# A change to a kernel

A Trainium2 kernel in Tile for eight cores. Each change is traced through the code before it is run; then its result is given, and at the end why.

## The reference

~~~python
import numpy as np
import jax
import jax.numpy as jnp
def _softmax(x, axis=-1):
    return jax.nn.softmax(x, axis=axis)
def _gelu(x):
    return jax.nn.gelu(x, approximate=True)
def _silu(x):
    return jax.nn.silu(x)
def _sigmoid(x):
    return jax.nn.sigmoid(x)
def _layernorm(x, axis=-1, eps=1e-05):
    m = jnp.mean(x, axis=axis, keepdims=True)
    v = jnp.var(x, axis=axis, keepdims=True)
    return (x - m) / jnp.sqrt(v + eps)
def _scatter_add(tgt, idx, src, axis=0):
    return tgt.at[idx].add(src)
def _segment_sum(src, seg, n):
    return jax.ops.segment_sum(src, seg, n)
kernel_name = 'mk_cond_resid_d1_seqx_r4_a0b8fd'
def setup_float32(seed: int=0):
    np.random.seed(seed)
    _w = jnp.asarray
    def _rec_inputs():
        import jax
        import jax.numpy as jnp
        _rk = jax.random.key(0)
        x = -0.000125 + 0.9999 * jax.random.normal(jax.random.fold_in(_rk, 1), (32, 256, 256), jnp.float32)
        _lenS = 256 - jax.random.randint(jax.random.fold_in(_rk, 7), (32,), 0, max(1, 256 // 4) + 1, jnp.int32)
        _lenS2 = 256 - jax.random.randint(jax.random.fold_in(_rk, 8), (32,), 0, max(1, 256 // 4) + 1, jnp.int32)
        cond_1024 = -0.00493535 + 1.00056 * jax.random.normal(jax.random.fold_in(_rk, 11), (32, 256), jnp.float32)
        return (x, cond_1024)
    x, cond_1024 = _rec_inputs()
    def _L0_cond_setup():
        import jax, jax.numpy as jnp
        import numpy as np
        import math
        N, T, D, H = (64, 128, 256, 256)
        key = jax.random.key(0)
        k1, k2, k3, k4 = jax.random.split(key, 4)
        x = jax.random.normal(k1, (N, T, D), dtype=jnp.float32)
        h0 = jax.random.normal(k2, (N, H), dtype=jnp.float32)
        Wx = jax.random.normal(k3, (D, 4 * H), dtype=jnp.float32) / math.sqrt(D)
        Wh = jax.random.normal(k4, (H, 4 * H), dtype=jnp.float32) / math.sqrt(H)
        b = jnp.zeros((4 * H,), dtype=jnp.float32)
        return {'x': x, 'h0': h0, 'Wx': Wx, 'Wh': Wh, 'b': b}
    _L0_cond_all = _L0_cond_setup()
    _L0_cond_in = {k: v for k, v in _L0_cond_all.items() if k in ('Wx', 'Wh', 'b')}
    del _L0_cond_all
    return {'x': x, 'cond_1024': cond_1024, 'L0_cond_Wx': _L0_cond_in['Wx'], 'L0_cond_Wh': _L0_cond_in['Wh'], 'L0_cond_b': _L0_cond_in['b']}
def reference_float32(x, cond_1024, L0_cond_Wx, L0_cond_Wh, L0_cond_b):
    import jax
    import jax.numpy as jnp
    def _L0_cond_ref(x, h0, Wx, Wh, b):
        import jax, jax.numpy as jnp
        import numpy as np
        import math
        N, T, D, H = (64, 128, 256, 256)
        Hdim = h0.shape[1]
        xW = jnp.einsum('ntd,dg->ntg', x, Wx) + b
        def step(carry, xw_t):
            prev_h, prev_c = carry
            a = xw_t + prev_h @ Wh
            i = jax.nn.sigmoid(a[:, :Hdim])
            f = jax.nn.sigmoid(a[:, Hdim:2 * Hdim])
            o = jax.nn.sigmoid(a[:, 2 * Hdim:3 * Hdim])
            g = jnp.tanh(a[:, 3 * Hdim:])
            next_c = f * prev_c + i * g
            next_h = o * jnp.tanh(next_c)
            return ((next_h, next_c), next_h)
        c0 = jnp.zeros_like(h0)
        _, hs = jax.lax.scan(step, (h0, c0), jnp.swapaxes(xW, 0, 1))
        return jnp.swapaxes(hs, 0, 1)
    x = x + _L0_cond_ref(x, cond_1024, L0_cond_Wx, L0_cond_Wh, L0_cond_b)
    return x
_drawn_inputs = setup_float32
def setup_float32(seed=0):
    import zlib
    import numpy as np
    out = dict(_drawn_inputs(seed))
    spreads = {'L0_cond_b': (0.0, 0.1)}
    factors = {'cond_1024': 4.679}
    for name, (base, spread) in spreads.items():
        noise = np.random.default_rng([zlib.crc32(name.encode()), seed]).standard_normal(out[name].shape)
        drawn = base * np.exp(spread * noise) if base else spread * noise
        out[name] = jnp.asarray(drawn.astype(out[name].dtype))
    for name, factor in factors.items():
        out[name] = (out[name] * factor).astype(out[name].dtype)
    return out
def setup_inputs():
    return {k: jnp.asarray(v).astype(jnp.bfloat16) for k, v in setup_float32(0).items()}
def reference(**inputs):
    out = reference_float32(**{k: v.astype(jnp.float32) for k, v in inputs.items()})
    return jax.tree.map(lambda v: v.astype(jnp.bfloat16), out)
~~~

## The kernel

This version passes the check below.

~~~python
from concourse import mybir
import concourse.bass as bass
from concourse.kernels.custom_comms.operand import get_peer_info
from concourse.libnrt import PhysicalAddress
from concourse.replica_groups import logical_to_physical_core_id
BF = mybir.dt.bfloat16
F32 = mybir.dt.float32
ACT = mybir.ActivationFunctionType
ALU = mybir.AluOpType
ENG = mybir.EngineType
AX = mybir.AxisListType
T = 256
S, L, W = 17, 14, 20
Q = T - S * L
K = W + L
R = 4
KA, KB = W - 1, K - 1
TOLC, TOLH = 2.0 ** -8, 2.0 ** -5
DIRECT = 3
ONE = 4
NBK = -(-W // L)
B = S + NBK
XP = R * B
XB = XP - R
HC = R * S
GC = 2 * S
def input_shard_spec():
    return {
        "x": (("core_a", "core_b", "hbm"), None, None),
        "cond_1024": (("core_a", "core_b", "hbm"), None),
    }
def jof(kk):
    return (kk - W) % L
def bof(kk):
    return (kk - W) // L + NBK
def sof(kk):
    return max(0, -((kk - W + Q) // L))
CH = {"i": 0, "f": 2, "o": 4, "g": 6}
def kernel(tc, ins, outs):
    nc = tc.nc
    x, cond = ins["x"], ins["cond_1024"]
    wx_d, wh_d, b_d = ins["L0_cond_Wx"], ins["L0_cond_Wh"], ins["L0_cond_b"]
    out = outs[0]
    mm = nc.tensor.matmul
    act = nc.scalar.activation
    tt = nc.vector.tensor_tensor
    with (
        tc.sbuf_pool(name="const", bufs=1) as const,
        tc.sbuf_pool(name="work", bufs=2) as work,
        tc.psum_pool(name="psum", bufs=1) as psum,
    ):
        xsb = const.tile([XP, L, 256], BF, name="xsb")
        wx = const.tile([128, 2, 1024], BF, name="wx")
        wh = const.tile([128, 2, 1024], BF, name="wh")
        bia = const.tile([128, 128], BF, name="bia")
        nc.vector.memset(bia[:], 0.0)
        h0 = const.tile([R, 256], BF, name="h0")
        xo2 = const.tile([4 * Q, 256], BF, name="xo2")
        jps = [jof(kk) for kk in range(L)]
        j0 = jps[0]
        jv = NBK * L - Q
        xblk = x[:, T - (S + NBK - 1) * L:T, :].rearrange("w (b j) d -> w b j d", j=L)
        def load_x(a, b):
            nc.sync.dma_start(out=xsb[0:XB, a:b], in_=xblk[:, :, a:b])
        load_x(j0, j0 + 4)
        wxv = wx_d[:, :].rearrange("(k p) g -> p k g", p=128)
        whv = wh_d[:, :].rearrange("(k p) g -> p k g", p=128)
        def load_w(dst, src, c, n):
            w = slice(CH[c] * 128, (CH[c] + n) * 128)
            nc.sync.dma_start(out=dst[:, :, w], in_=src[:, :, w])
        load_w(wx, wxv, "i", 2)
        load_w(wx, wxv, "o", 4)
        nc.sync.dma_start(out=bia[0:8], in_=b_d[:].rearrange("(m p) -> m p", p=128))
        load_w(wx, wxv, "f", 2)
        for n in "figo":
            load_w(wh, whv, n, 2)
        nc.sync.dma_start(out=h0[:], in_=cond[:, :])
        load_x(j0 + 4, L)
        if j0 > 0:
            load_x(0, j0)
        nc.sync.dma_start(out=xo2[:], in_=x[:, 0:Q, :])
        zz = const.tile([128, 384], BF, name="zz")
        nc.vector.memset(zz[:], 0.0)
        warm = const.tile([128, 1], F32, name="warm")
        act(warm[:], zz[:, 0:1], ACT.Sigmoid)
        idt = const.tile([128, 128], BF, name="idt")
        nc.vector.memset(idt[:], 0.0)
        sel = const.tile([128, 8, HC], BF, name="sel")
        nc.vector.memset(sel[:], 0.0)
        nc.gpsimd.affine_select(
            out=idt[:], in_=idt[:], compare_op=ALU.not_equal, fill=1.0, base=0, pattern=[[-1, 128]], channel_multiplier=1,
        )
        nc.gpsimd.affine_select(
            out=sel[:], in_=sel[:], compare_op=ALU.not_equal, fill=1.0, base=0,
            pattern=[[-1, 8], [0, HC]], channel_multiplier=1,
        )
        hB = [const.tile([128, 2, R, S], BF, name=f"hst{u}") for u in range(2)]
        cA = const.tile([128, 2, R, S], F32, name="cA")
        hS = const.tile([128, 2, R, S], BF, name="hS")
        cS = const.tile([128, 2, R, S], F32, name="cS")
        hX = const.tile([128, 2, R, Q], BF, name="hX")
        selx = const.tile([XB, R, S], BF, name="selx")
        one = const.tile([128, 1], BF, name="one")
        good = const.tile([128, 2], BF, name="good")
        goods = const.tile([128, 8, 2], BF, name="goods")
        thr = const.tile([128, 2], F32, name="thr")
        dev = const.tile([128, 2], F32, name="dev")
        flag = const.tile([1, 1], mybir.dt.int32, name="flag")
        xT = const.tile([128, L, 2, R, B], BF, name="xT")
        xwA = const.tile([128, L, 8, R, B], BF, name="xw")
        bT = const.tile([128, 8, 1, 1], F32, name="bT")
        pieces = [(HC, j, 2) for j in range(0, L - ONE, 2)] + [(HC, j, 1) for j in range(L - ONE, L)] + [(Q * R, 0, 1)]
        NP = len(pieces) - 1
        osb = [const.tile([m, n, 256], BF, name=f"osb{u}") for u, (m, j, n) in enumerate(pieces)]
        every = [const.tile([m, 8, n, 256], BF, name=f"every{u}") for u, (m, j, n) in enumerate(pieces[:NP])]
        land = [const.tile([128, 8, R, n * 256], BF, name=f"land{n}") for n in (1, 2)]
        used = [0, 0]
        stage = []
        for m, j, n in pieces:
            stage.append(land[n - 1][used[n - 1]:used[n - 1] + m // R])
            used[n - 1] += m // R
        nc.vector.memset(cA[:], 0.0)
        nc.vector.memset(one[:], 1.0)
        bank = {n: psum.tile([128, 512], F32, name=f"b{n}") for n in ("f0", "f1", "i0", "i1", "g", "o")}
        pb = [psum.tile([128, 512], F32, name=f"bp{b}") for b in range(2)]
        tb = bank["o"][:, 2 * HC:2 * HC + 2 * XP]
        def gall(n, kk, g):
            if kk == 0 and g == 1 and n in "go":
                b = bank[{"g": "f0", "o": "i1"}[n]]
            else:
                b = bank[f"{n}{g if kk >= DIRECT else 0}"] if n in "fi" else bank[n]
            return b[:, 0:2 * HC].rearrange("p (m r s) -> p m r s", m=2, r=R)
        def gv(g, n, kk):
            return gall(n, kk, g)[:, :, 2 * g:2 * g + 2, sg(kk)]
        def sg(kk):
            return slice(sof(kk), S)
        def xs(kk):
            return slice(sof(kk) + bof(kk), S + bof(kk))
        px = [b[:, 0:4 * XP].rearrange("p (m r b) -> p m r b", m=4, r=R) for b in pb]
        def bs(kk):
            return slice(0 if jof(kk) >= jv else 1, B)
        def prep_mm(kk, ms):
            for m in ms:
                b = m // 4
                for k in range(2):
                    mm(px[b][:, m % 4, :, bs(kk)], wx[:, k, m * 128:(m + 1) * 128], xT[:, jof(kk), k, :, bs(kk)], start=(k == 0), stop=(k == 1))
        def prep_ev(kk, b, eng=None):
            c = bs(kk)
            dst = xwA[:, jof(kk), 4 * b:4 * b + 4, :, c]
            bb = bT[:, 4 * b:4 * b + 4].broadcast_to([128, 4, R, c.stop - c.start])
            if (eng or "av"[b]) == "a":
                t = work.tile([128, 4, R, B], F32, name="pe0")
                nc.scalar.copy(t[:, :, :, c], px[b][:, :, :, c])
                nc.gpsimd.tensor_tensor(out=dst, in0=t[:, :, :, c], in1=bb, op=ALU.add)
            else:
                tt(out=dst, in0=px[b][:, :, :, c], in1=bb, op=ALU.add)
        def transp(j, pt):
            pv = pt.rearrange("p (k r b) -> p k r b", k=2, r=R)
            for k in range(2):
                xk = xsb[:, j, k * 128:(k + 1) * 128]
                if j >= jv:
                    mm(pv[:, k, :, 0], xk, idt[0:XP, XB:XP], start=True, stop=True)
                mm(pv[:, k, :, 1:B], xk[0:XB], idt[0:XB, 0:XB].rearrange("p (r b) -> p r b", r=R), start=True, stop=True)
        def transp_ev(j, pt, eng):
            a = slice(0 if j >= jv else 1, B)
            src, dst = pt.rearrange("p (q b) -> p q b", b=B)[:, :, a], xT[:, j].rearrange("p k r b -> p (k r) b")[:, :, a]
            if eng == "v":
                nc.vector.tensor_copy(dst, src)
            else:
                nc.scalar.copy(dst, src)
        def dummy(n, dst):
            mm(dst[:, 0:n], zz[:, 0:128], zz[:, 0:n], start=True, stop=True)
        def inj(g, kk, names):
            for n in names:
                mm(gv(g, n, kk), idt[:], xwA[:, jof(kk), CH[n]:CH[n] + 2, 2 * g:2 * g + 2, xs(kk)], start=True, stop=False)
        def inj2x(kk, n):
            c, dst = CH[n], gall(n, kk, 0)[:, :, :, sg(kk)]
            for m in range(2):
                for k in range(2):
                    mm(dst[:, m], wx[:, k, (c + m) * 128:(c + m + 1) * 128], xT[:, jof(kk), k, :, xs(kk)], start=(m == 0 and k == 0), stop=False)
        def inj2b(kk, n):
            c, dst = CH[n], gall(n, kk, 0)[:, :, :, sg(kk)]
            sv = sel[:, c:c + 2, 0:R * (S - sof(kk))].rearrange("p c (r s) -> p c r s", r=R)
            mm(dst, bia[:], sv, start=False, stop=(kk == 0))
        def inj1(g, n):
            c, dst = CH[n], gv(g, n, 0)
            for m in range(2):
                for k in range(2):
                    mm(dst[:, m], wx[:, k, (c + m) * 128:(c + m + 1) * 128], xT[:, j0, k, 2 * g:2 * g + 2, xs(0)], start=(m == 0 and k == 0), stop=False)
            mm(dst, bia[:], sel[:, c:c + 2, 0:2 * (S - sof(0))].rearrange("p c (r s) -> p c r s", r=2), start=False, stop=True)
        def inj2(kk, n):
            inj2x(kk, n)
            inj2b(kk, n)
        def hb(kk):
            return hS if kk == KA else hB[kk % 2]
        def cb(kk):
            return cS if kk == KA else cA
        def hmm(g, kk, n):
            if kk == 0:
                return
            dst = gv(g, n, kk)
            for m in range(2):
                for k in range(2):
                    c0 = (CH[n] + m) * 128
                    mm(dst[:, m], wh[:, k, c0:c0 + 128], hb(kk - 1)[:, k, 2 * g:2 * g + 2, sg(kk)], start=False, stop=(k == 1 and m == 1))
        def hmm2(kk, n):
            dst = gall(n, kk, 0)[:, :, :, sg(kk)]
            for m in range(2):
                for k in range(2):
                    c0 = (CH[n] + m) * 128
                    mm(dst[:, m], wh[:, k, c0:c0 + 128], hb(kk - 1)[:, k, :, sg(kk)], start=False, stop=(k == 1 and m == 1))
        tmp = [dict(), dict()]
        def gate(g, kk, n):
            t = tmp[g][n] = work.tile([128, 2, 2, S], BF if n == "o" else F32, name=f"s{n}{g}")
            act(t[:, :, :, sg(kk)], gv(g, n, kk), ACT.Tanh if n == "g" else ACT.Sigmoid)
        def tanhc(g, kk):
            t = tmp[g]["t"] = work.tile([128, 2, 2, S], BF, name=f"th{g}")
            act(t[:, :, :, sg(kk)], cb(kk)[:, :, 2 * g:2 * g + 2, sg(kk)], ACT.Tanh)
        def fc(g, kk):
            if kk == 0:
                return
            t = tmp[g]["fc"] = work.tile([128, 2, 2, S], F32, name=f"fc{g}")
            tt(out=t[:, :, :, sg(kk)], in0=tmp[g]["f"][:, :, :, sg(kk)], in1=cb(kk - 1)[:, :, 2 * g:2 * g + 2, sg(kk)], op=ALU.mult)
        def ig(g, kk):
            t = tmp[g]["ig"] = work.tile([128, 2, 2, S], F32, name=f"ig{g}")
            tt(out=t[:, :, :, sg(kk)] if kk > 0 else cb(0)[:, :, 2 * g:2 * g + 2, sg(0)], in0=tmp[g]["i"][:, :, :, sg(kk)], in1=tmp[g]["g"][:, :, :, sg(kk)], op=ALU.mult)
        def cadd(g, kk):
            if kk == 0:
                return
            tt(out=cb(kk)[:, :, 2 * g:2 * g + 2, sg(kk)], in0=tmp[g]["fc"][:, :, :, sg(kk)], in1=tmp[g]["ig"][:, :, :, sg(kk)], op=ALU.add)
        def hout(g, kk):
            tt(out=hb(kk)[:, :, 2 * g:2 * g + 2, sg(kk)], in0=tmp[g]["o"][:, :, :, sg(kk)], in1=tmp[g]["t"][:, :, :, sg(kk)], op=ALU.mult)
        def flat(a):
            return a.rearrange("p r s -> p (r s)")
        def out_x(kk):
            mm(pb[kk % 2][0:HC, 0:256], flat(selx[:]), xsb[0:XB, jof(kk)], start=True, stop=False)
        def out_mm(kk):
            for k in range(2):
                mm(pb[kk % 2][0:HC, k * 128:(k + 1) * 128], flat(hB[kk % 2][:, k]), idt[:], start=False, stop=(k == 1))
        def out_ev(kk):
            j = jof(kk)
            u = j // 2 if j < L - ONE else (L - ONE) // 2 + j - (L - ONE)
            dst, src = osb[u][:, j - pieces[u][1]], pb[kk % 2][0:HC]
            nc.scalar.copy(dst, src[:, 0:256])
            return u if j - pieces[u][1] == pieces[u][2] - 1 else None
        def out_first():
            mm(pb[1][0:Q * R, 0:256], idt[0:Q * R, 0:Q * R], xo2[:], start=True, stop=False)
            for k in range(2):
                mm(pb[1][0:Q * R, k * 128:(k + 1) * 128], flat(hX[:, k]), idt[:], start=False, stop=(k == 1))
        def scale():
            for n, (b, tol) in enumerate(((cS, TOLC), (hS, TOLH))):
                nc.vector.tensor_reduce(out=thr[:, n:n + 1], in_=b[:].rearrange("p a r s -> p (a r) s"), op=ALU.max, axis=AX.XY, apply_absolute_value=True)
                nc.gpsimd.tensor_scalar(out=thr[:, n:n + 1], in0=thr[:, n:n + 1], scalar1=tol, scalar2=None, op0=ALU.mult)
        def check():
            ds = [const.tile([128, 2 * R, S - 1], F32, name=f"d{n}") for n in range(2)]
            for d, a, b in zip(ds, (cA, hB[KB % 2]), (cS, hS)):
                a, b = (t[:].rearrange("p a r s -> p (a r) s") for t in (a, b))
                tt(out=d[:], in0=a[:, :, 0:S - 1], in1=b[:, :, 1:S], op=ALU.subtract)
            for n in range(2):
                nc.vector.tensor_reduce(out=dev[:, n:n + 1], in_=ds[n][:], op=ALU.max, axis=AX.XY, apply_absolute_value=True)
            tt(out=good[:], in0=thr[:], in1=dev[:], op=ALU.is_ge)
        ov = out[:, Q:T, :].rearrange("(R w) (s j) d -> w s R j d", R=8, j=L)
        def store(u):
            m, j, n = pieces[u]
            ev = every[u][:].rearrange("(w s) R n d -> w s R (n d)", w=R)
            for w in range(R):
                nc.sync.dma_start(out=ov[w, :, :, j:j + n].rearrange("s R n d -> s R (n d)"), in_=ev[w])
        def send(col, u, rank, to):
            m, o = pieces[u][0] // R, osb[u][:].rearrange("p n d -> p (n d)")
            bits = [1 << b for b in range(16) if to.peer_dma_mask >> b & 1]
            col.remote_dma_fused([
                bass.RemoteDMATransfer(
                    dma_engine_mask=sum(bits[w::R]), srcs=[bass.Src(o[w * m:(w + 1) * m])],
                    dsts=[bass.Dst(stage[u][:, rank, w], rid=to.peer_routing_id, pnc=to.peer_pid, write_sem=col.sems[u].sem)])
                for w in range(R)
            ])
        def store_stage(u):
            m, j, n = pieces[u]
            if u == NP:
                dst = out[:, 0:Q, :].rearrange("b t d -> t b d")
            else:
                dst = out[:, Q:T, :].rearrange("b (s j) d -> b s j d", j=L)[:, :, j:j + n].rearrange("b s j d -> s b (j d)")
            nc.sync.dma_start(out=dst, in_=stage[u][:].rearrange("s R w e -> s (R w) e"))
        with (
            tc.collective(replica_groups=[list(range(8))], shared_outs=[t[:] for t in land] + [goods[:]], sems=NP + 2) as col,
            tc.manual_schedule(engines={ENG.PE, ENG.Activation, ENG.DVE, ENG.Pool}),
        ):
            nc.gpsimd.dma_start(out=xsb[XB:XP, jv:L], in_=x[:, 0:L - jv, :])
            for u in range(2):
                nc.vector.memset(hB[u][:], 0.0)
            for i in range(19):
                dummy(128, bank["f1"])
            for n, (b, e) in enumerate(zip(("f0", "i1"), "va")):
                transp(jps[n], bank[b][:, 0:2 * XP])
                transp_ev(jps[n], bank[b][:, 0:2 * XP], e)
            for i in range(4):
                dummy(128, bank["f1"])
            tc2, tc3 = (b[:, 4 * XP:6 * XP] for b in pb)
            hp = pb[1][:, 6 * XP:6 * XP + 2 * R].rearrange("p (k r) -> p k r", k=2)
            inj2x(0, "i")
            for i in range(4):
                dummy(128, bank["f1"])
            inj2b(0, "i")
            for g in range(2):
                inj1(g, "g")
            for g in range(2):
                gate(g, 0, "i")
                gate(g, 0, "g")
            for g in range(2):
                ig(g, 0)
            for g in range(2):
                inj1(g, "o")
            mm(pb[1][:, 0:8], bia[:], idt[:, 0:8], start=True, stop=True)
            transp(jps[2], tc3)
            transp(jps[3], tc2)
            for g in range(2):
                tanhc(g, 0)
            for g in range(2):
                gate(g, 0, "o")
            nc.vector.tensor_copy(bT[:, :, 0, 0], pb[1][:, 0:8])
            transp_ev(jps[2], tc3, "v")
            transp_ev(jps[3], tc2, "a")
            for g in range(2):
                hout(g, 0)
            for kk in range(1, DIRECT):
                for n in "fig":
                    inj2(kk, n)
                for n in "fig":
                    hmm2(kk, n)
                for g in range(2):
                    for n in "fig":
                        gate(g, kk, n)
                fc(0, kk)
                ig(0, kk)
                fc(1, kk)
                cadd(0, kk)
                ig(1, kk)
                cadd(1, kk)
                inj2(kk, "o")
                hmm2(kk, "o")
                for g in range(2):
                    gate(g, kk, "o")
                prep_mm(kk + 2, range(8))
                if kk == W - Q - 1:
                    for k in range(2):
                        mm(hp[:, k], h0[:, k * 128:(k + 1) * 128], idt[:R, :R], start=True, stop=True)
                pt = tc3 if kk == DIRECT - 1 else tc2
                transp(jps[kk + 3], pt)
                if kk == DIRECT - 1:
                    transp(jps[kk + 4], tb)
                tanhc(0, kk)
                transp_ev(jps[kk + 3], pt, "a")
                tanhc(1, kk)
                for g in range(2):
                    hout(g, kk)
                if kk == W - Q - 1:
                    nc.scalar.copy(hB[kk % 2][:, :, :, 0], hp)
                if kk < DIRECT - 1:
                    prep_ev(kk + 2, 0)
                    prep_ev(kk + 2, 1)
            def gates(g, kk):
                early = "fig" if g == 0 else "fi"
                if g == 0:
                    inj(g, kk, early)
                for n in "fig":
                    if n not in early:
                        inj(g, kk, n)
                    hmm(g, kk, n)
                    gate(g, kk, n)
                inj(g, kk, "o")
                hmm(g, kk, "o")
            for kk in range(DIRECT, K):
                pk = kk + 2 if DIRECT <= kk + 2 < L + DIRECT else None
                ek = kk + 1 if DIRECT <= kk + 1 < L + DIRECT else None
                ok = kk - 1 if kk - 1 >= W else None
                gates(0, kk)
                if ek is not None and kk > DIRECT:
                    prep_ev(ek, 1)
                if kk > DIRECT:
                    hout(1, kk - 1)
                fc(0, kk)
                ig(0, kk)
                cadd(0, kk)
                gate(0, kk, "o")
                if kk == DIRECT:
                    prep_ev(ek, 0)
                    prep_ev(ek, 1)
                if W - Q < kk <= W:
                    nc.scalar.copy(hX[:, :, :, kk - 1 - W + Q], hb(kk - 1)[:, :, :, 0])
                inj(1, kk, "fi")
                if pk is not None:
                    prep_mm(pk, range(6, 8))
                if kk + 3 < L:
                    transp_ev(jps[kk + 3], tb, "a")
                gates(1, kk)
                if ok is not None:
                    out_x(ok)
                    out_mm(ok)
                elif kk == W:
                    out_first()
                elif pk is None:
                    dummy(384, pb[0])
                fc(1, kk)
                ig(1, kk)
                tanhc(0, kk)
                hout(0, kk)
                gate(1, kk, "o")
                if pk is not None:
                    prep_mm(pk, range(4))
                    prep_ev(pk, 0)
                    prep_mm(pk, range(4, 6))
                if kk + 4 < L:
                    transp(jps[kk + 4], tb)
                cadd(1, kk)
                if kk == L:
                    nc.gpsimd.tensor_copy(selx[:], idt[0:XB, 0:XB].rearrange("p (r b) -> p r b", r=R)[:, :, NBK - 1:B - 1])
                if ok is not None:
                    out_ev(ok)
                elif kk == W:
                    nc.scalar.copy(osb[NP][:, 0], pb[1][0:Q * R, 0:256])
                tanhc(1, kk)
                if kk == KA + 2:
                    scale()
            hout(1, K - 1)
            out_x(K - 1)
            out_mm(K - 1)
            out_ev(K - 1)
            check()
            order = [NP, *range(NP)]
            for arm in tc.SwitchCoreId([ENG.Pool, ENG.SP]):
                node, rank = arm.node_id_4, arm.logical % 8
                phys = [logical_to_physical_core_id(arm.logical - rank + r, node) for r in range(8)]
                chip = [PhysicalAddress.from_phys(p, node_id=node) for p in phys]
                to = [get_peer_info(pa, chip[0]) for pa in chip]
                for u in order:
                    send(col, u, rank, to[rank])
                if rank == 0:
                    for u in order:
                        col.wait_inc(col.sems[u], sum(bin(t.peer_dma_mask).count("1") for t in to), acquire=[stage[u]])
                        store_stage(u)
            n = col.remote_dma_broadcast_einops(goods[:], good[:], remote_sem=col.sems[-1], repeat="R p f -> S p R f")
            col.wait_inc(col.sems[-1], n, acquire=[goods[:]])
            mm(pb[K % 2][0:1, 0:16], one[:], goods[:].rearrange("p R f -> p (R f)"), start=True, stop=True)
            with nc.allow_low_precision("a count up to 2048"):
                nc.vector.tensor_reduce(out=flag[:], in_=pb[K % 2][0:1, 0:16], op=ALU.add, axis=AX.X)
        ngood = nc.values_load(flag[0:1, 0:1], min_val=0, max_val=2048, skip_runtime_bounds_check_because="sum of 2048 zeros and ones")
        with tc.If(ngood < 2048):
            hE = hB[(K - 1) % 2]
            xj = const.tile([128, 2, 8, R, S], BF, name="xj")
            xoj = const.tile([XB, 2, 256], BF, name="xoj")
            osF = const.tile([HC, L, 256], BF, name="osF")
            with tc.For_i(0, S):
                hN = work.tile([128, 2, R, S], BF, name="hN")
                cN = work.tile([128, 2, R, S], F32, name="cN")
                nc.vector.tensor_copy(hN[:], hE[:])
                nc.vector.tensor_copy(cN[:], cA[:])
                nc.vector.tensor_copy(hE[:, :, :, 0], hS[:, :, :, 0])
                nc.vector.tensor_copy(cA[:, :, :, 0], cS[:, :, :, 0])
                for a in range(2):
                    nc.vector.tensor_copy(hE[:, a, :, 1:S], hN[:, a, :, 0:S - 1])
                    nc.vector.tensor_copy(cA[:, a, :, 1:S], cN[:, a, :, 0:S - 1])
                with tc.For_i(0, L // 2) as p:
                    for u in range(2):
                        nc.vector.tensor_copy(xj[:, u], xwA[:, bass.ds(p * 2 + u, 1), :, :, NBK:B].rearrange("p o m r s -> p (o m) r s"))
                    nc.vector.tensor_copy(xoj[:], xsb[0:XB, bass.ds(p * 2, 2)])
                    for u in range(2):
                        kk = W + u
                        po = pb[u][0:HC]
                        mm(po[:, 0:256], flat(selx[:]), xoj[:, u], start=True, stop=False)
                        fF = work.tile([128, 2, R, S], F32, name="fF")
                        iF = work.tile([128, 2, R, S], F32, name="iF")
                        gF = work.tile([128, 2, R, S], F32, name="gF")
                        oF = work.tile([128, 2, R, S], BF, name="oF")
                        tF = work.tile([128, 2, R, S], BF, name="tF")
                        for n, dst in (("f", fF), ("i", iF), ("g", gF), ("o", oF)):
                            b = bank[n + "0" if n in "fi" else n][:, 0:2 * HC].rearrange("p (m r s) -> p m r s", m=2, r=R)
                            c = CH[n]
                            mm(b, idt[:], xj[:, u, c:c + 2], start=True, stop=False)
                            for m in range(2):
                                for k in range(2):
                                    mm(b[:, m], wh[:, k, (c + m) * 128:(c + m + 1) * 128], hB[(kk - 1) % 2][:, k], start=False, stop=(k == 1 and m == 1))
                            act(dst[:], b, ACT.Tanh if n == "g" else ACT.Sigmoid)
                        tt(out=fF[:], in0=fF[:], in1=cA[:], op=ALU.mult)
                        tt(out=iF[:], in0=iF[:], in1=gF[:], op=ALU.mult)
                        tt(out=cA[:], in0=fF[:], in1=iF[:], op=ALU.add)
                        act(tF[:], cA[:], ACT.Tanh)
                        tt(out=hB[kk % 2][:], in0=oF[:], in1=tF[:], op=ALU.mult)
                        for k in range(2):
                            mm(po[:, k * 128:(k + 1) * 128], flat(hB[kk % 2][:, k]), idt[:], start=False, stop=(k == 1))
                        nc.scalar.copy(osF[:, bass.ds(p * 2 + u, 1)].rearrange("p o d -> p (o d)"), po[:, 0:256])
            with tc.collective(replica_groups=[list(range(8))], shared_outs=[e[:] for e in every[:NP]], sems=1) as col:
                n = sum(
                    col.remote_dma_broadcast_einops(
                        every[u][:].rearrange("p R n d -> p R (n d)"), osF[:, j:j + n].rearrange("p n d -> p (n d)"),
                        remote_sem=col.sems[0], repeat="R p f -> S p R f")
                    for u, (m, j, n) in enumerate(pieces[:NP])
                )
                col.wait_inc(col.sems[0], n, acquire=[e[:] for e in every[:NP]])
            for u in range(NP):
                store(u)
~~~

## The check

Each version is built for the chip and then run in the instruction-level simulator with its race detector on. The run must end, and the outputs must be finite and agree with the reference within bounds. A version can fail by a data race, a semaphore race, a deadlock, NaN or inf, wrong values, a read of memory that it has not written, or a refusal by the build. The simulator fills memory that was never written with NaN and refuses most reads of bytes that still belong to an earlier tile. Tile gives a tile its slot at its first write; tiles of one tag take their slots in the order in which the code first writes them, while other ready work may be reordered; a deadlock over slots is found when the kernel is built.

## Change 1, to the kernel above

~~~diff
--- before.py
+++ after.py
@@ -123,7 +123,7 @@
         nc.vector.memset(one[:], 1.0)
         bank = {n: psum.tile([128, 512], F32, name=f"b{n}") for n in ("f0", "f1", "i0", "i1", "g", "o")}
         pb = [psum.tile([128, 512], F32, name=f"bp{b}") for b in range(2)]
-        tb = bank["o"][:, 2 * HC:2 * HC + 2 * XP]
+        tb = pb[1][:, 4 * XP:6 * XP]
         def gall(n, kk, g):
             if kk == 0 and g == 1 and n in "go":
                 b = bank[{"g": "f0", "o": "i1"}[n]]
@@ -388,7 +388,7 @@
                 if W - Q < kk <= W:
                     nc.scalar.copy(hX[:, :, :, kk - 1 - W + Q], hb(kk - 1)[:, :, :, 0])
                 inj(1, kk, "fi")
-                if pk is not None:
+                if pk is not None and kk > DIRECT:
                     prep_mm(pk, range(6, 8))
                 if kk + 3 < L:
                     transp_ev(jps[kk + 3], tb, "a")
@@ -408,7 +408,7 @@
                 if pk is not None:
                     prep_mm(pk, range(4))
                     prep_ev(pk, 0)
-                    prep_mm(pk, range(4, 6))
+                    prep_mm(pk, range(4, 6 if kk > DIRECT else 8))
                 if kk + 4 < L:
                     transp(jps[kk + 4], tb)
                 cadd(1, kk)
~~~

### Trace

1. Diff, hunk by hunk.
 - Hunk 1: `tb` moves from `bank["o"]` columns 136:288 to `pb[1][:, 4 * XP:6 * XP]`. With XP = 76 that is columns 304:456.
 - Hunk 2: the early `prep_mm(pk, range(6, 8))` is skipped at kk = 3 (DIRECT). It writes `px[1]`, which lies in `pb[1]`.
 - Hunk 3: at kk = 3 the later call becomes `range(4, 8)`. It is still `range(4, 6)` for kk > 3. The bank is again `pb[1]`.

2. Constants: Q = 256 - 238 = 18, K = 34, NBK = 2, B = 19, XP = 76, XB = 72, HC = 68, jv = 10. `px[b]` covers columns 0:304 of `pb[b]`, `hp` covers 456:464 of `pb[1]`, and `tc3` comes from `tc2, tc3 = (b[:, 4 * XP:6 * XP] for b in pb)`. So `tc3` is `pb[1]` columns 304:456. The new `tb` and `tc3` name exactly the same bytes. The region ends at 456 of 512, inside one bank.

3. Are both names ever live together? `tc3` is used first for `transp(jps[2], tc3)` and read by `transp_ev(jps[2], tc3, "v")`, before any use of `tb`. At kk = 1, `pt` is `tc2` and `tb` is not touched. That trip closes on `pt = tc3 if kk == DIRECT - 1 else tc2`.

4. The kk = 2 trip: `pt` is `tc3`, and the code issues `transp(jps[5], tc3)`. Then `if kk == DIRECT - 1: transp(jps[kk + 4], tb)` issues `transp(jps[6], tb)`. Only after that does `transp_ev(jps[kk + 3], pt, "a")` read `tc3`. Here jps[5] = (5 - 20) % 14 = 13 and jps[6] = 0.

5. What does the copy see? `transp(13, tc3)` has 13 >= jv, so it writes b = 0 and b = 1..18 for both k. `transp(0, tb)` has 0 < jv, so it writes b = 1..18 only, with `start=True`, which overwrites. Both are PE writes, and the Trainium skill states that matmuls complete in program order, so the second write stands. The copy into `xT[:, 13]` therefore takes b = 0 from column 13 and b = 1..18 from x at j = 0. All values are written and finite, and the tile is the same one, so nothing stops the read.

6. Could an order put the copy between the transposes? PE and Activation are under `tc.manual_schedule`, with the copy written after both transposes. Tile's dependence on the bank's latest writer makes it wait for the second transpose, so the wrong read is fixed rather than a race.

7. Does the wrong value reach an output? At kk = 3, `prep_mm(5, ...)` multiplies `xT[:, 13]` by `wx`, and `prep_ev` stores it in `xwA[:, 13]`. `inj` reads that slot at kk = 5, 19 and 33. At kk = 33, `bof` is 13 // 14 + 2 = 2 and `sof` is 0, so `xs` is 2:19. All 17 segments take the wrong projection. The last output position of every segment, t = 18 + 14s + 13, gets gates driven by the x of 13 steps earlier. At kk = 19 the same wrong input enters just before the kept outputs and disturbs the carried state.

8. Could the repair branch hide it? The branch under `tc.If(ngood < 2048)` reads `xwA` again through `xj`, so it repeats the wrong projection. The residual comes from `xsb`, which is right, but the h term at those positions is off by amounts of order tenths.

9. The remaining trips of `tb`: at kk = 3, `transp_ev(jps[6], tb, "a")` still reads j = 0, correctly. `transp(jps[7], tb)` comes later, after that read. At kk = 9, `transp(jps[13], tb)` is the last, read at kk = 10. `prep_mm(pk, range(6, 8))` runs between write and read for kk > 3; its `start` clears the accumulate bits of the bank, not the data, per the Trainium skill's PSUM page, and the transposes are complete single groups.

10. The moved `prep_mm`: at kk = 3, m = 6, 7 now follow m = 4, 5, after `prep_ev(4, 1)` has read the old `px[1]`, and `prep_ev(5, 1)` at kk = 4 follows all four. `prep_mm(5)` also comes after `transp_ev(jps[5])`. Each pair of k matmuls is adjacent, so no group is split. `out_x` first uses `pb` at kk = 21, long after the last transpose. These hunks lose nothing.

11. Weighing: one fault, certain on every schedule, is that j = 13's transpose is overwritten by j = 0's before its copy. No hang, race, NaN or build refusal precedes it. The forecast is finite output that disagrees with the reference at one position in fourteen and near it.

Verdict before the run: it gives wrong values (chance of passing: 3 in 100).

### Result

The version gave wrong values.

~~~text
AssertionError: relative error 7.619280e-02 > 2e-2
assert 0.07619279629427887 < 0.02
~~~

## Trying a fix

Steps 4, 5 and 7 found this fault. The relative error 7.619280e-02 against the bound 2e-2 fits `xT[:, 13]` holding j = 0's columns for b = 1..18. The repair tried here gives `transp(jps[5], pt)` bytes other than `tb`: `tc2`, whose previous copy belongs to kk = 1.

~~~diff
--- before.py
+++ after.py
@@ -345,5 +345,5 @@
                     for k in range(2):
                         mm(hp[:, k], h0[:, k * 128:(k + 1) * 128], idt[:R, :R], start=True, stop=True)
-                pt = tc3 if kk == DIRECT - 1 else tc2
+                pt = tc2
                 transp(jps[kk + 3], pt)
                 if kk == DIRECT - 1:
~~~

At kk = 2 j = 13 now goes to `pb[0]` columns 304:456 and j = 0 to the same columns of `pb[1]`. The kk = 1 copy out of `tc2` precedes the new write, and `px[0]` ends at column 304 with its groups complete. `prep_mm(5, range(4))` writes the bank after the copy. The new risk is an order on the bank between PE and Activation, which Tile supplies from program order. No second fault shows behind the first. Chance of passing: 95 in 100.

The patched version passed the check.

The pass confirms that the clash of `tb` and `tc3` was the fault in the simulator; the patched version was not run on a chip. It cures: j = 13 gets its own bytes, and `tb` stays out of `bank["o"]`. Given up is the alternation at kk = 2: the write to `tc2` must follow kk = 1's copy out of it. That order was already there, since `prep_mm(4, ...)`, ahead of it on PE, waits for the copy of `px[0]` in `prep_ev(3, 0)`, which comes later on Activation. Hunks 2 and 3 were not tested alone. No other place needs mending.

## Why change 1 failed

The rule comes from the code: a value that is still to be read must be copied out before its bytes are overwritten. Before the change `tb` lay in `bank["o"]`, apart from `tc3`, so both transposes of kk = 2 could stand at once. A chip would be harmed too: per the Trainium skill, matmuls complete in program order, so the second write stands.

The trace in hindsight. Steps 4 and 5 decided it, and both hold; steps 6 and 7 carried the fault to the outputs. Step 3 is wrong that the trip of kk = 1 closes on the `pt` line: that trip's transpose and copy come after it, which changes nothing. Step 7 stops short of one place: kk = 19 also feeds `hX` for t = 17, through `xs(19)` = 1:18. The size in step 8, "of order tenths", was a guess; the message gives only a relative error of about 0.076. The result settles that no race or build refusal came first. The moved `prep_mm` of step 10 stands in the patched version, which supports that it is harmless in the simulator.

To carry over. When a scratch name is moved onto a PSUM region that another name already covers, list every write and copy under both names in program order and check that each value still needed is copied out before its bytes are overwritten, above all in the trip where the two names hand over.
